# A change to a kernel

A Trainium2 kernel in raw Bass. Each change is traced through the code before it is run; then its result is given, and at the end why.

## The inputs

The reference program's inputs, by name, type and shape:

~~~text
x: float32 [1250, 512]
src: int32 [40000]
dst: int32 [40000]
edge_attr_20: float32 [40000, 20]
edge_attr_3: float32 [40000, 3]
edge_weight: float32 [40000]
L0_gnn_W1: float32 [512, 512]
L0_gnn_b1: float32 [512]
L0_gnn_W2: float32 [512, 512]
L0_gnn_b2: float32 [512]
L1_gnn_W_self1: float32 [512, 512]
L1_gnn_W_neigh1: float32 [512, 512]
L1_gnn_b1: float32 [512]
L1_gnn_W_self2: float32 [512, 512]
L1_gnn_W_neigh2: float32 [512, 512]
L1_gnn_b2: float32 [512]
L2_gnn_W: float32 [512, 512]
L2_gnn_bias: float32 [512]
L3_gnn_W_in2f_s: float32 [128, 128]
L3_gnn_W_in2f_v: float32 [128, 128]
L3_gnn_Wf1: float32 [20, 128]
L3_gnn_bf1: float32 [128]
L3_gnn_Wf2: float32 [128, 768]
L3_gnn_bf2: float32 [768]
L3_gnn_W1_s: float32 [256, 128]
L3_gnn_W1_v: float32 [256, 128]
L3_gnn_W2_s: float32 [128, 128]
L3_gnn_W2_v: float32 [128, 128]
~~~

## The kernel

This version passes the check below. Parts that the changes do not touch are left out, as marked.

~~~python
import math
from contextlib import ExitStack
import numpy as np
import concourse.bass as bass
from concourse import mybir
P = 128
N, D, E = 1250, 512, 40000
NT = (N + P - 1) // P
TAIL = N - (NT - 1) * P
KT = D // P
PIECES = [(0, 512), (512, 512), (1024, N - 1024)]
EP, EJ = 125, 320
LJ = 32
PAIR, SRC = 0, 1
BUCKETS = [NT * NT, NT]
AB = 4
PAIR_CHUNKS = 2 * AB * math.ceil((E + NT * NT * (P - 1)) // P / (2 * AB))
GROUP = 4
USED = (E + NT * (P - 1)) // P
FOURS = math.ceil((USED - 3 * NT) / 4)
LISTS = [(4, FOURS, 0), (2, NT, 80), (1, NT, 96)]
assert FOURS <= 80 and FOURS * 4 + NT * 3 >= USED and NT % 2 == 0
EMPTY = USED
SRC_CHUNKS = 8 * math.ceil((EMPTY + GROUP) / 8)
CHUNKS = [PAIR_CHUNKS, SRC_CHUNKS]
GROUPS = FOURS + NT // 2 + math.ceil(NT / GROUP)
def items_of(g):
    if g < FOURS:
        return [(g, 0, 4)]
    if g < FOURS + NT // 2:
        return [(LISTS[1][2] + 2 * (g - FOURS) + k, 2 * k, 2) for k in range(2)]
    one = GROUP * (g - FOURS - NT // 2)
    return [(LISTS[2][2] + one + k, k, 1) for k in range(min(GROUP, NT - one))]
def items_before(g):
    return sum(len(items_of(k)) for k in range(g)) if isinstance(g, int) else g
def chunks_of(g):
    return sum(n for _, _, n in items_of(g)) if isinstance(g, int) else GROUP
def loads_in(i, s):
    return sum(len(items_of(2 * k + s)) for k in range(i + 1)) if isinstance(i, int) else i + 1
LOOP_TO = (FOURS - 2) // 2
assert 2 * (LOOP_TO - 1) + 3 < FOURS
BLOCKS_J = EJ // LJ
PERM_BLOCKS = [1, 4, 6, 8]
DMA_BLOCKS = [t for t in range(BLOCKS_J) if t not in PERM_BLOCKS]
DMA_COLS = [t * LJ + c for t in DMA_BLOCKS for c in range(LJ)]
PERM_COLS = [j for j in range(EJ) if j // LJ not in DMA_BLOCKS]
PARTS_W = 3
FIELDS = 2 + PARTS_W
RING = 4
HALF_B = 5
STEP = 4
PERM_LAG = 3
PERM_FROM = 2 * LJ // STEP + PERM_LAG
LATE = EJ // STEP - PERM_FROM + 2 * PERM_LAG
LAST = 16
PAIR_COLS, SRC_COLS = 4, 32
STAGED = 4
BURST = 8
FILL = SRC_CHUNKS // 8
assert SRC_CHUNKS % FILL == 0
C_ONE, C_Y, C_R, C_SRC, C_DST = 20, 21, 24, 25, 26
ATT = 21
SIDE = C_DST - ATT
PRODUCTS = 6
AW_COLS = (NT - 1) * N + NT * P
MSG = 8 * P
Y0 = float(1.0 / np.sqrt(4.0 * np.pi))
Y1_SCALE = float(np.sqrt(3.0 / (4.0 * np.pi)))
EPS = 1e-5
STAGES = [("l0_xT", NT), ("l0_up", NT), ("l0_agg", 12), ("l0_down", NT),
# ... lines 71 to 73 left out
NB = 8
def build(nc, x, src, dst, edge_attr_20, edge_attr_3, edge_weight,
# ... lines 76 to 78 left out
    ALU, ACT, AX = mybir.AluOpType, mybir.ActivationFunctionType, mybir.AxisListType
    ds = bass.ds
    pair_table = nc.dram_tensor("pair_table", [P * PAIR_CHUNKS, PAIR_COLS], f32, kind="Internal").ap()
    src_table = nc.dram_tensor("src_table", [P * SRC_CHUNKS, SRC_COLS], f32, kind="Internal").ap()
    records = nc.dram_tensor("records", [EP, EJ * SRC_COLS], f32, kind="Internal").ap()
    z_table = nc.dram_tensor("z_table", [N, D], f32, kind="Internal").ap()
    ctx = ExitStack()
    with ctx:
        def sb(name, shape, dt=f32):
            return ctx.enter_context(nc.sbuf_tensor(name, shape, dt))
        def sem(name):
            return ctx.enter_context(nc.semaphore(name))
        adj_t = sb("adj_t", [P, 2 * AW_COLS])
        adj = adj_t[:, :].rearrange("p (k n) -> p k n", k=2)
        with nc.sbuf_tensor("dense", [P, NT * D + 2 * KT * N], f32) as dense:
            pass
        dense_r = sb("dense_r", [P, NT * D + 2 * KT * N], f32r)
        xb = dense[:, 0:NT * D].rearrange("p (t n) -> p t n", t=NT)
        T1 = dense[:, NT * D:NT * D + KT * N].rearrange("p (k n) -> p k n", k=KT)
        T2 = dense[:, NT * D + KT * N:NT * D + 2 * KT * N].rearrange("p (k n) -> p k n", k=KT)
        xa_t = sb("xa", [P, NT * D])
# ... lines 100 to 102 left out
        PAIR_AT = 7168
# ... lines 104 to 128 left out
        def carve(parts, n, dt=f32):
            words = n if dt != bf16 else (n + 1) // 2
            v = adj_t[0:parts, at[0]:at[0] + words]
            at[0] += words
            return v if dt == f32 else v.bitcast(dt)
# ... lines 134 to 157 left out
        CLEAR_FROM, CLEAR_TO = 6500, EJ * BUCKETS[PAIR] // 2
# ... lines 159 to 171 left out
        assert KT * N <= 5000
        xT0 = adj_t[:, 0:KT * N].rearrange("p (k n) -> p k n", k=KT)
        at[0] = 0
        agg = carve(P, NT * MSG)
        zg = carve(P, 2 * GROUP * D).rearrange("p (s c n) -> p s c n", s=2, c=GROUP)
        recg = carve(P, 2 * GROUP * SRC_COLS).rearrange("p (s c w) -> p s c w", s=2, c=GROUP)
        side = carve(P, 2 * GROUP * SIDE).rearrange("p (s c w) -> p s c w", s=2, c=GROUP)
        dsti = carve(P, 2 * GROUP, i32).rearrange("p (s c) -> p s c", s=2)
        msg = carve(P, GROUP * (MSG + P)).rearrange("p (c n) -> p c n", c=GROUP)
        h32 = carve(P, D)
        att = carve(P, 2 * GROUP * PRODUCTS * ATT, bf16).rearrange("p (s c k w) -> p s c k w", s=2, c=GROUP, k=PRODUCTS)
        att_rest = carve(P, GROUP * ATT).rearrange("p (c w) -> p c w", c=GROUP)
        fT = carve(PRODUCTS * ATT, 2 * D, bf16).rearrange("p (s n) -> p s n", s=2)
        identb = carve(P, P, bf16)
        sp = carve(P, D)
        vy = carve(P, GROUP * P).rearrange("p (c n) -> p c n", c=GROUP)
        oh = carve(P, GROUP * P).rearrange("p (c n) -> p c n", c=GROUP)
        aT = carve(P, 2 * MSG).rearrange("p (s m n) -> p s m n", s=2, m=8)
        wf2_hi, wf2_lo = [dense_r[:, NT * D + 2 * N + k * D:NT * D + 2 * N + (k + 1) * D] for k in range(2)]
        h_hi, h_lo = [dense_r[:, NT * D + KT * N + 2 * k * D:NT * D + KT * N + 2 * (k + 1) * D].rearrange("p (s n) -> p s n", s=2) for k in range(2)]
        ones_r = dense_r[:, NT * D + 3 * N:NT * D + 3 * N + P]
        bf2_r = dense_r[:, NT * D + 3 * N + P:NT * D + 3 * N + P + D]
        svT = T1[:, 1, 0:2 * P].rearrange("p (s n) -> p s n", s=2)
        w1vT = aT[:, 0, 0:2, :]
        assert at[0] <= 2 * AW_COLS
        wl = wring[:, :, :, :].rearrange("p a b c -> p (a b c)")
        wl_at = [0]
        def wcarve(parts, n, dt=f32):
            words = n if dt != bf16 else n // 2
            v = wl[0:parts, wl_at[0]:wl_at[0] + words]
            wl_at[0] += words
            return v if dt == f32 else v.bitcast(dt)
        in_w = wcarve(P, 2 * P).rearrange("p (k n) -> p k n", k=2)
        w1s = wcarve(P, 2 * P).rearrange("p (k n) -> p k n", k=2)
        w1v = wcarve(P, 2 * P).rearrange("p (k n) -> p k n", k=2)
        w2sv = wcarve(P, 2 * P).rearrange("p (k n) -> p k n", k=2)
        wf1_f = wcarve(PRODUCTS * ATT, P)
        wf1_h = wcarve(PRODUCTS * ATT, P, bf16)
        wf1_sb = wcarve(PRODUCTS * ATT, P, bf16)
        part_w = wcarve(PRODUCTS * ATT, 4)
        wf2_sb = wcarve(P, D)
        bf2_f = wcarve(P, D)
        bf2_t = wcarve(P, D)
        bf2_lo = wcarve(P, D)
        half_t = wcarve(P, 1)
        stat = ybuf[:, 0:2 * NT].rearrange("p (k t) -> p k t", k=2)
        wf2_raw = T1[:, 0, 0:D]
        ps = [ctx.enter_context(nc.psum_tensor(f"ps{i}", [P, 512], f32)) for i in range(6)]
        ps67 = ctx.enter_context(nc.psum_tensor("ps67", [P, 1024], f32))
# ... lines 221 to 252 left out
        sq_ready, norm_ready = sem("sq_ready"), sem("norm_ready")
        var_ready, std_ready = sem("var_ready"), sem("std_ready")
        pair_rec_ready = sem("pair_rec_ready")
        ones_ready = sem("ones_ready")
# ... lines 257 to 260 left out
        loops_out = sem("loops_out")
        sel_ready = sem("sel_ready")
        selw_ready = sem("selw_ready")
        blk_done, blk_added = sem("blk_done"), sem("blk_added")
        full = sem("full")
        done = {name: sem("done_" + name) for name, _ in STAGES}
        w_in = [sem(f"w_in{k}") for k in range(2)]
        bias_in, b1_in = sem("bias_in"), sem("b1_in")
        z_out = sem("z_out")
        l3w_in, l3w_ready = sem("l3w_in"), sem("l3w_ready")
        in_w_ready = sem("in_w_ready")
        rec_in = [sem(f"rec_in{k}") for k in range(2)]
        z_in = [[sem(f"z_in{s}{c}") for c in range(GROUP)] for s in range(2)]
        dsti_ready, att_step, side_ready = sem("dsti_ready"), sem("att_step"), sem("side_ready")
        fT_done, fT_ready, u_done, sp_ready, h_ready = sem("fT_done"), sem("fT_ready"), sem("u_done"), sem("sp_ready"), sem("h_ready")
        hi_ready, lo_ready = sem("hi_ready"), sem("lo_ready")
        sp_chain = sem("sp_chain")
        vy_first, vy_chain = sem("vy_first"), sem("vy_chain")
        oh_ready = sem("oh_ready")
        filt_done, msg_a, msg_ready, cmul_ready = sem("filt_done"), sem("msg_a"), sem("msg_ready"), sem("cmul_ready")
        scat_chunk = sem("scat_chunk")
        agg_added = sem("agg_added")
        agg_zero = sem("agg_zero")
        t_done, aT_ready, sv_done, svT_ready, o_done, o_read = sem("t_done"), sem("aT_ready"), sem("sv_done"), sem("svT_ready"), sem("o_done"), sem("o_read")
        act_sv, v_done = sem("act_sv"), sem("v_done")
        wT_done, wT_copied, w12_done, w12_ready = sem("wT_done"), sem("wT_copied"), sem("w12_done"), sem("w12_ready")
        y_ready, out_done = sem("y_ready"), sem("out_done")
        def wait_alone(eng, s, value):
            eng.wait_ge(s, value).then_inc(tick, 1)
        class Chain:
            def __init__(self, eng, s):
                self.eng, self.s, self.n = eng, s, 0
            def __call__(self, ins):
                self.n += 1
                ins.then_inc(self.s, 1)
                self.eng.wait_ge(self.s, self.n)
        first = {}
        total = 0
        for name, count in STAGES:
            first[name] = total
            total += count
        place = [(name, k) for name, count in STAGES for k in range(count)]
        def rows_of(t):
            return P if t < NT - 1 else TAIL
        PAIR_SCATTERED = 16 * len(DMA_COLS) // 2
        SRC_SCATTERED = 16 * EJ // 2
        AB_IT = PAIR_CHUNKS // (2 * AB)
        L3_LOADS = 8 + 2 * PRODUCTS
        block = ctx.enter_context(nc.Block())
        @block.sync
        def _(sp_eng):
# ... lines 312 to 365 left out
            def load_group(i, s):
                g = 2 * i + s
                if not isinstance(i, int) or i > 0:
                    wait_alone(sp_eng, att_step, 4 * (g - 1))
                    wait_alone(sp_eng, side_ready, g - 1)
                    wait_alone(sp_eng, dsti_ready, g - 1)
                for slot, c, n in items_of(g) if isinstance(g, int) else [(g, 0, GROUP)]:
                    at = sp_eng.value_load(src_at[0:1, ds(slot, 1)], min_val=0, max_val=EMPTY * SRC_COLS)
                    sp_eng.dma_start(recg[:, s, c:c + n, :].rearrange("p c w -> p (c w)"),
                                     tsrc[:, ds(at, n * SRC_COLS)]).then_inc(rec_in[s], 16)
# ... lines 376 to 386 left out
            for t in range(NT):
                sp_eng.wait_ge(y_ready, t + 1)
                sp_eng.dma_start(out[t * P:t * P + rows_of(t), :], xa[0:rows_of(t), t, :]).then_inc(out_done, 16)
            sp_eng.wait_ge(out_done, 16 * NT)
        @block.gpsimd
        def _(pool):
            g = nc.gpsimd
            link = Chain(pool, gchain)
            link(g.memset(window[:, :], 0.0))
            link(g.memset(window[:, LJ - 1:LJ], 1.0))
# ... lines 397 to 418 left out
            g.memset(rec0[:, :, C_ONE:C_ONE + 1], 1.0).then_inc(recs_ready, 1)
            pool.wait_ge(pair_rec_ready, 2)
            pool.wait_ge(filled, 16 * (2 + SRC_CHUNKS // FILL))
            for q, j in enumerate(DMA_COLS):
                m, k = q // (2 * BURST), (q // BURST) % 2
                if j % LJ == 0:
                    pool.wait_ge(rows_ready[PAIR], DMA_BLOCKS.index(j // LJ) + 1)
                if q % BURST == 0 and m > 0:
                    pool.wait_ge(pair_scat[k], 16 * BURST * m)
                g.indirect_dma_start(out=pair_table, out_offset=bass.IndirectOffsetOnAxis(ap=rows_i[PAIR][0:EP, j:j + 1].bitcast(u32), axis=0),
                                     in_=pair_rec[:, j, :], in_offset=None).then_inc(pair_scat[k], 16)
            def stage(i, k):
                j = i * (2 * STAGED) + k * STAGED
                pool.dma_start(st_rec[0:EP, k, :], records[:, ds(j * SRC_COLS, STAGED * SRC_COLS)]).then_inc(st_load[k], 16)
                g.tensor_copy(st_idx[0:EP, k, :], rows_i[SRC][0:EP, ds(j, STAGED)]).then_inc(staged, 1)
            def scatter(i, k):
                wait_alone(pool, staged, 2 * i + k + 1)
                wait_alone(pool, st_load[k], 16 * (i + 1))
                for c in range(STAGED):
                    g.indirect_dma_start(out=src_table, out_offset=bass.IndirectOffsetOnAxis(ap=st_idx[0:EP, k, c:c + 1].bitcast(u32), axis=0),
                                         in_=st_rec[0:EP, k, c * SRC_COLS:(c + 1) * SRC_COLS], in_offset=None).then_inc(src_scat[k], 16)
            def turn(i):
                for k in range(2):
                    if not isinstance(i, int) or i > 0:
                        wait_alone(pool, src_scat[k], 16 * STAGED * i)
                    stage(i, k)
                    scatter(i, k)
            pool.wait_ge(rows_ready[SRC], BLOCKS_J)
            pool.wait_ge(rec_out, 16)
            turn(0)
            with pool.Fori(1, EJ // (2 * STAGED)) as i:
                turn(i)
            def split(i, s):
                gi = 2 * i + s
                wait_alone(pool, rec_in[s], 16 * loads_in(i, s))
                if not (isinstance(gi, int) and gi < 2):
                    wait_alone(pool, fT_done, gi - 1)
                x, parts = recg[:, s, :, 0:ATT], att[:, s, :, :, :]
                g.tensor_copy(parts[:, :, 0:3, :], x.unsqueeze(2).to_broadcast([P, GROUP, 3, ATT])).then_inc(att_step, 1)
                wait_alone(pool, att_step, 4 * gi + 1)
                g.tensor_tensor(att_rest, x, parts[:, :, 0, :], ALU.subtract).then_inc(att_step, 1)
                wait_alone(pool, att_step, 4 * gi + 2)
                g.tensor_copy(parts[:, :, 3:5, :], att_rest.unsqueeze(2).to_broadcast([P, GROUP, 2, ATT])).then_inc(att_step, 1)
                wait_alone(pool, att_step, 4 * gi + 3)
                g.tensor_tensor(parts[:, :, 5, :], att_rest, parts[:, :, 3, :], ALU.subtract).then_inc(att_step, 1)
            def gather(i, s, c):
                gi = 2 * i + s
                n = GROUP * gi + c
                if c == 0:
                    wait_alone(pool, rec_in[s], 16 * loads_in(i, s))
                    if not (isinstance(gi, int) and gi < 2):
                        wait_alone(pool, msg_ready, GROUP * (gi - 1))
                        wait_alone(pool, cmul_ready, GROUP * (gi - 1))
                    g.tensor_copy(side[:, s, :, :], recg[:, s, :, ATT:ATT + SIDE]).then_inc(side_ready, 1)
                    g.tensor_copy(dsti[:, s, :], recg[:, s, :, C_DST]).then_inc(dsti_ready, 1)
                    wait_alone(pool, dsti_ready, gi + 1)
                    if isinstance(gi, int) and gi == 0:
                        pool.wait_ge(z_out, 16 * NT)
                if not (isinstance(n, int) and n < 2 * GROUP):
                    wait_alone(pool, msg_ready, n - 2 * GROUP + 1)
                g.indirect_dma_start(out=zg[:, s, c, :], out_offset=None, in_=z_table,
                                     in_offset=bass.IndirectOffsetOnAxis(ap=dsti[:, s, c:c + 1].bitcast(u32), axis=0)).then_inc(z_in[s][c], 16)
            def hidden_lo(i, s):
                gi = 2 * i + s
                wait_alone(pool, hi_ready, gi + 1)
                if not (isinstance(gi, int) and gi < 2):
                    wait_alone(pool, filt_done, GROUP * (gi - 1))
                g.tensor_tensor(h_lo[:, s, :], h32, h_hi[:, s, :], ALU.subtract).then_inc(lo_ready, 1)
            def group(i, s, one=True, two=True):
                nxt = (i, 1) if s == 0 else (i + 1, 0)
                if two:
                    split(i + 1, s)
                if one:
                    count = chunks_of(2 * i + s + 1)
                    gather(*nxt, 0)
                    gather(*nxt, 1)
                    hidden_lo(*nxt)
                    for c in range(2, count):
                        gather(*nxt, c)
            pool.wait_ge(full, first["l2_agg"] + NT)
            g.memset(agg, 0.0).then_inc(agg_zero, 1)
            split(0, 0)
            split(0, 1)
            for c in range(GROUP):
                gather(0, 0, c)
            hidden_lo(0, 0)
            group(0, 0)
            group(0, 1)
            with pool.Fori(1, LOOP_TO) as i:
                group(i, 0)
                group(i, 1)
            for k in range(2 * LOOP_TO, GROUPS):
                group(k // 2, k % 2, one=k + 1 < GROUPS, two=k + 2 < GROUPS)
        @block.tensor
        def _(pe):
            mm = nc.tensor.matmul
            def bank_for(name, k):
                n = first[name] + k
                if n >= NB:
                    before, kb = place[n - NB]
                    pe.wait_ge(done[before], kb + 1)
                return bank[n % NB]
            def agg_T(name, feats, ready, k_of):
                for m in range(KT):
                    for q, (c0, w) in enumerate(PIECES):
                        b = bank_for(name, m * 3 + q)
                        for t in range(NT):
                            if m == 0 and q == 0 and ready is not None:
                                pe.wait_ge(ready, t + 1)
                            last = mm(b[:, 0:w], feats[:, t, m * P:(m + 1) * P], adj[:, k_of, t * N + c0:t * N + c0 + w],
                                      start=t == 0, stop=t == NT - 1)
                        last.then_inc(full, 1)
            def transposed(name, feats, ready):
                for t in range(NT):
                    b, r = bank_for(name, t), rows_of(t)
                    if ready is not None:
                        pe.wait_ge(ready, t + 1)
                    for m in range(KT):
                        last = nc.tensor.transpose(b[:, m * P:m * P + r], feats[0:r, t, m * P:(m + 1) * P], ident[0:r, 0:r])
                    last.then_inc(full, 1)
            def rows_product(name, parts):
                for t in range(NT):
                    b, r = bank_for(name, t), rows_of(t)
                    for a, (lhs, w) in enumerate(parts):
                        for k in range(KT):
                            last = mm(b[0:r, :], lhs[:, k, t * P:t * P + r], w[:, k, :], start=a == 0 and k == 0,
                                      stop=a == len(parts) - 1 and k == KT - 1)
                    last.then_inc(full, 1)
# ... lines 547 to 551 left out
            def at_block(s, t):
                n = HALF_B if s == PAIR else BLOCKS_J
                return bases[s][t // n][:, t % n * BUCKETS[s]:(t % n + 1) * BUCKETS[s]]
            def count_pairs():
                B = BUCKETS[PAIR]
                W = HALF_B * B
                for t in range(BLOCKS_J):
                    b, c0 = counts[t // HALF_B], t % HALF_B * B
                    if t % HALF_B == 0:
                        mm(b[0:LJ, 0:W], zeros_w[0:EP, 0:LJ], zeros_w[0:EP, 0:W], start=True, stop=False)
                    pe.wait_ge(ind_ready[PAIR], t + 1)
                    for j in range(LJ):
                        mm(b[0:LJ, c0:c0 + B], window[0:EP, LJ - 1 - j:2 * LJ - 1 - j], ind[PAIR][:, t * LJ + j, :], start=False, stop=False)
                    if t % HALF_B == HALF_B - 1:
                        mm(b[0:LJ, 0:W], zeros_w[0:EP, 0:LJ], zeros_w[0:EP, 0:W], start=False, stop=True).then_inc(cnt_done[PAIR], 1)
            def column_bases(s):
                B = BUCKETS[s]
                pe.wait_ge(cnt_sb_ready[s], 2 - s)
                for t in range(BLOCKS_J):
                    for t2 in range(t + 1):
                        lhs = tri2[:, :] if t2 == t else onesb[0:LJ, 0:2 * LJ]
                        mm(at_block(s, t)[0:2 * LJ, :], lhs, cnt_sb[s][:, t2 * B:(t2 + 1) * B], start=t2 == 0, stop=t2 == t)
                for t in range(BLOCKS_J):
                    last = mm(totals[s], onesb[0:LJ, :], cnt_sb[s][:, t * B:(t + 1) * B], start=t == 0, stop=t == BLOCKS_J - 1)
                last.then_inc(base_done[s], 1)
            def pair_places(n):
                B = BUCKETS[PAIR]
                b, t, j = bank[4 + n % 2], n * STEP // LJ, n * STEP % LJ
                if n >= 2:
                    pe.wait_ge(pos_read[PAIR], n - 1)
                mm(b[0:EP, 0:STEP * B], trib[0:EP, 0:EP], ind[PAIR][:, n * STEP:(n + 1) * STEP, :].rearrange("p a b -> p (a b)"), start=True, stop=False)
                for c in range(STEP):
                    col = ident2[:, j + c:j + c + 1].to_broadcast([2 * LJ, EP])
                    last = mm(b[0:EP, c * B:(c + 1) * B], col, base_parts[0:2 * LJ, t * B:(t + 1) * B], start=False, stop=c == STEP - 1)
                last.then_inc(pos_done[PAIR], 1)
            def src_places(t):
                b = bank[4 + t % 2]
                if t >= 2:
                    pe.wait_ge(pos_read[SRC], t - 1)
                mm(b[0:EP, 0:LJ * NT], trib[0:EP, 0:EP], ind[SRC][:, t * LJ:(t + 1) * LJ, :].rearrange("p a b -> p (a b)"), start=True, stop=False)
                pe.wait_ge(mask_made, t + 1)
                mm(b[0:EP, 0:LJ * NT], onesb[0:2 * LJ, 0:EP], base_mask[:, t % 2, :, :].rearrange("p j b -> p (j b)"), start=False, stop=True).then_inc(pos_done[SRC], 1)
            def chunk_places():
                tiles = math.ceil(PAIR_CHUNKS / P)
                pe.wait_ge(offs_ready, tiles)
                for t in range(tiles):
                    last = mm(bank[3][0:1, t * P:(t + 1) * P], offcol[:, t:t + 1], ident[:, :], start=True, stop=True)
                last.then_inc(off_done, 1)
            def permute(count):
                for q in range(turned[0], min(turned[0] + count, len(PERM_COLS))):
                    r = q % RING
                    pe.wait_ge(hi_made, q + 1)
                    pe.wait_ge(scaled_made, q + 1)
                    for k in range(FIELDS):
                        last = mm(fields[k][:, 0:PAIR_CHUNKS], scaled[0:EP, r, k, :], oh_hi[0:EP, r, :],
                                  start=q == 0 and k < 3, stop=q == len(PERM_COLS) - 1 and k != 2 and k != 3)
                    last.then_inc(perm_step, 1)
                    turned[0] = q + 1
            def x_transposed(t):
                b, r = bank[2], rows_of(t)
                if t == 0:
                    pe.wait_ge(x_in, 33)
                if t >= 1:
                    pe.wait_ge(done["l0_xT"], t)
                for m in range(KT):
                    last = nc.tensor.transpose(b[:, m * P:m * P + r], xa[0:r, t, m * P:(m + 1) * P], ident[0:r, 0:r])
                last.then_inc(full, 1)
            def x_up(t):
                b, r = bank[3], rows_of(t)
                if t == 0:
                    pe.wait_ge(w_in[0], 16)
                pe.wait_ge(done["l0_xT"], t + 1)
                if t >= 1:
                    pe.wait_ge(done["l0_up"], t)
                for k in range(KT):
                    last = mm(b[0:r, :], xT0[:, k, t * P:t * P + r], wring[:, 0, k, :], start=k == 0, stop=k == KT - 1)
                last.then_inc(full, 1)
# ... lines 629 to 651 left out
            def blocks(i, h):
                for c in range(h * AB, (h + 1) * AB):
                    n = i * (2 * AB) + c
                    if c == h * AB and not (isinstance(i, int) and i == 0):
                        pe.wait_ge(blk_added, n - AB)
                    pe.wait_ge(selw_ready, n + 1)
                    mm(bank[c][:, 0:P], sel_b[:, c, 0, :], sel_b[:, c, 1, :], start=True, stop=True)
                    mm(bank[c][:, P:2 * P], sel_f[:, c, 0, :], sel_f[:, c, 1, :], start=True, stop=True).then_inc(blk_done, 1)
# ... lines 660 to 722 left out
            def attrs_T(i, s):
                gi = 2 * i + s
                pe.wait_ge(att_step, 4 * gi + 4)
                if not (isinstance(i, int) and gi == 0):
                    pe.wait_ge(fT_ready, gi)
                for c in range(GROUP):
                    last = nc.tensor.transpose(fT_bank[:, c * P:(c + 1) * P], att[:, s, c, :, :].rearrange("p k w -> p (k w)"), identb)
                last.then_inc(fT_done, 1)
            def filter_in(i, s):
                gi = 2 * i + s
                pe.wait_ge(fT_ready, gi + 1)
                if not (isinstance(i, int) and gi == 0):
                    pe.wait_ge(h_ready, gi)
                mm(bU, wf1_sb, fT[:, s, :], start=True, stop=True).then_inc(u_done, 1)
            def filter_out(i, s, c):
                n = GROUP * (2 * i + s) + c
                if c == 0:
                    pe.wait_ge(hi_ready, 2 * i + s + 1)
                    pe.wait_ge(lo_ready, 2 * i + s + 1)
                if not (isinstance(n, int) and n < GROUP):
                    pe.wait_ge(msg_ready, n - GROUP + 1)
                e = slice(c * P, (c + 1) * P)
                mm(bW[c], h_hi[:, s, e], wf2_hi, start=True, stop=False)
                mm(bW[c], h_hi[:, s, e], wf2_lo, start=False, stop=False)
                mm(bW[c], h_lo[:, s, e], wf2_hi, start=False, stop=False)
                mm(bW[c], ones_r, bf2_r, start=False, stop=True).then_inc(filt_done, 1)
# ... lines 749 to 762 left out
            def group(i, s, one=True, two=True):
                nxt = (i, 1) if s == 0 else (i + 1, 0)
                count = chunks_of(2 * i + s)
                alone = isinstance(i, int) and 2 * i + s >= FOURS
                if count > 2:
                    filter_out(i, s, 2)
                scatter(i, s, 0)
                if two:
                    attrs_T(i + 1, s)
                if count > 3:
                    filter_out(i, s, 3)
                scatter(i, s, 1)
                if two:
                    filter_in(i + 1, s)
                for c in range(2, count):
                    if one and alone:
                        filter_out(*nxt, c - 2)
                    scatter(i, s, c)
                    if one and not alone:
                        filter_out(*nxt, c - 2)
# ... lines 783 to 807 left out
            def sums_T(t):
                s = t % 2
                if t >= 2:
                    pe.wait_ge(aT_ready, 2 * (t - 1))
                for m in range(8):
                    col = t * MSG + m * P
                    last = nc.tensor.transpose(tbank[s][m // 4][:, (m % 4) * P:(m % 4) * P + P], agg[:, col:col + P], ident[:, :])
                last.then_inc(t_done, 1)
            def mixed(t):
# ... lines 817 to 825 left out
                for m in range(3):
                    for k in range(2):
                        last = mm(obank[s][:, (1 + m) * P:(2 + m) * P], aT[:, s, 2 + 3 * k + m, :], w1v[:, k, :], start=k == 0, stop=k == 1)
                last.then_inc(v_done, 1)
            def outputs(t):
                s = t % 2
                pe.wait_ge(svT_ready, t + 1)
                mm(obank[s][:, 0:P], svT[:, s, :], w2sv[:, 0, :], start=True, stop=True).then_inc(o_done, 1)
# ... lines 834 to 842 left out
        def _(act):
            A = nc.scalar.activation
# ... lines 845 to 852 left out
            def taken(name, k):
                act.wait_ge(full, first[name] + k + 1)
                return bank[(first[name] + k) % NB]
            def copies_T(name, to=T2):
                for t in range(NT):
                    r = rows_of(t)
                    A(to[:, :, t * P:t * P + r], taken(name, t).rearrange("p (k n) -> p k n", k=KT)[:, :, 0:r], ACT.Copy).then_inc(done[name], 1)
            scaled_to = [0]
            def scale(count):
                for q in range(scaled_to[0], min(scaled_to[0] + count, len(PERM_COLS))):
                    r, j = q % RING, PERM_COLS[q]
# ... lines 864 to 875 left out
            act.wait_ge(sq_ready, 1)
            A(tmp_f, tmp_f, ACT.Sqrt).then_inc(norm_ready, 1)
            scale(3)
            for t in range(NT + 1):
# ... lines 880 to 884 left out
                if t:
                    r = rows_of(t - 1)
                    act.wait_ge(full, first["l0_xT"] + 2 * t + (t < NT))
                    A(xa[0:r, t - 1, :], bank[3][0:r, :], ACT.Copy).then_inc(done["l0_up"], 1)
                scale(2)
            scale(len(PERM_COLS))
            def sel_w(i, h):
                for c in range(h * AB, (h + 1) * AB):
                    n = i * (2 * AB) + c
                    act.wait_ge(sel_ready, n + 1)
                    A(sel_f[:, c, 0, :], sel_b[:, c, 0, :], ACT.Copy)
                    A(sel_f[:, c, 1, :], sel_b[:, c, 1, :], ACT.Copy, scale=dense[:, ds(n * PAIR_COLS + (PAIR_AT + 2), 1)]).then_inc(selw_ready, 1)
            for h in range(2):
                sel_w(0, h)
# ... lines 899 to 905 left out
            def roots(a):
                for t in range(NT):
                    r = rows_of(t)
                    act.wait_ge(var_ready, a * NT + t + 1)
                    A(lnt[0:r, 8:9], lnt[0:r, 8:9], ACT.Sqrt).then_inc(std_ready, 1)
            roots(0)
            copies_T("l1_xT")
# ... lines 913 to 925 left out
            def attrs(i, s):
                gi = 2 * i + s
                act.wait_ge(fT_done, gi + 1)
                if not (isinstance(gi, int) and gi < 2):
                    act.wait_ge(u_done, gi - 1)
                A(fT[:, s, :], fT_bank, ACT.Copy).then_inc(fT_ready, 1)
            def softplus_exp(i, s):
                gi = 2 * i + s
                act.wait_ge(u_done, gi + 1)
                if not (isinstance(gi, int) and gi == 0):
                    act.wait_ge(h_ready, gi)
                A(sp, bank[1], ACT.Abs).then_inc(sp_chain, 1)
                act.wait_ge(sp_chain, 2 * gi + 1)
                A(sp, sp, ACT.Exp, scale=-1.0).then_inc(sp_chain, 1)
            def softplus_log(i, s):
                gi = 2 * i + s
                act.wait_ge(sp_chain, 2 * gi + 2)
                A(sp, sp, ACT.Ln, scale=0.5, bias=half_t).then_inc(sp_ready, 1)
            def c_part(i, s, c):
                n = GROUP * (2 * i + s) + c
                act.wait_ge(msg_a, n + 1)
                if not (isinstance(n, int) and n < GROUP):
                    act.wait_ge(scat_chunk, n - GROUP + 1)
                for k in range(3):
                    last = A(msg[:, c, (2 + k) * P:(3 + k) * P], msg[:, c, MSG:MSG + P], ACT.Copy,
                             scale=side[:, s, c, C_Y - ATT + k:C_Y - ATT + k + 1])
                last.then_inc(cmul_ready, 1)
            def hidden_hi(i, s):
                gi = 2 * i + s
                act.wait_ge(h_ready, gi + 1)
                if not (isinstance(gi, int) and gi < 2):
                    act.wait_ge(filt_done, GROUP * (gi - 1))
                A(h_hi[:, s, :], h32, ACT.Copy).then_inc(hi_ready, 1)
            def first_vy(i, s, c):
                n = GROUP * (2 * i + s) + c
                act.wait_ge(z_in[s][c], 16 * (i + 1))
                if c == 0:
                    act.wait_ge(side_ready, 2 * i + s + 1)
                if not (isinstance(n, int) and n < GROUP):
                    act.wait_ge(msg_ready, n - GROUP + 1)
                A(vy[:, c, :], zg[:, s, c, P:2 * P], ACT.Copy, scale=side[:, s, c, C_Y - ATT:C_Y - ATT + 1]).then_inc(vy_first, 1)
            def group(i, s, one=True, two=True):
                nxt = (i, 1) if s == 0 else (i + 1, 0)
                count = chunks_of(2 * i + s)
                first_vy(i, s, 1)
                c_part(i, s, 0)
                if count > 2:
                    first_vy(i, s, 2)
                c_part(i, s, 1)
                if one:
                    hidden_hi(*nxt)
                if two:
                    attrs(i + 1, s)
                if count > 3:
                    first_vy(i, s, 3)
                if count > 2:
                    c_part(i, s, 2)
                if two:
                    softplus_exp(i + 1, s)
                if one:
                    first_vy(*nxt, 0)
                if count > 3:
                    c_part(i, s, 3)
                if two:
                    softplus_log(i + 1, s)
# ... lines 991 to 997 left out
            attrs(0, 1)
            act.wait_ge(w12_done, 1)
            A(w1v, bank[7][:, 0:2 * P].rearrange("p (k n) -> p k n", k=2), ACT.Copy).then_inc(w12_ready, 1)
            hidden_hi(0, 0)
            softplus_exp(0, 1)
            softplus_log(0, 1)
            first_vy(0, 0, 0)
            group(0, 0)
            group(0, 1)
            with act.Fori(1, LOOP_TO) as i:
                group(i, 0)
                group(i, 1)
            for g in range(2 * LOOP_TO, GROUPS):
                group(g // 2, g % 2, one=g + 1 < GROUPS, two=g + 2 < GROUPS)
            def sums(t):
                s = t % 2
                act.wait_ge(t_done, t + 1)
                if t >= 2:
                    act.wait_ge(v_done, t - 1)
                for h in range(2):
                    A(aT[:, s, 4 * h:4 * h + 4, :].rearrange("p m n -> p (m n)"), bank[4 * s + h], ACT.Copy).then_inc(aT_ready, 1)
            def root(t):
                r = rows_of(t)
                act.wait_ge(var_ready, 3 * NT + t + 1)
                link(A(stat[0:r, 1, t:t + 1], stat[0:r, 1, t:t + 1], ACT.Ln))
                A(stat[0:r, 1, t:t + 1], stat[0:r, 1, t:t + 1], ACT.Exp, scale=-0.5).then_inc(std_ready, 1)
            sums(0)
            for t in range(NT):
                s = t % 2
                if t + 1 < NT:
                    sums(t + 1)
                act.wait_ge(sv_done, t + 1)
                if t >= 2:
                    act.wait_ge(svT_ready, t - 1)
                sv = bank[2 + 4 * s]
                spt = sp[:, s * P:(s + 1) * P]
                link(A(spt, sv[:, 0:P], ACT.Abs))
                link(A(spt, spt, ACT.Exp, scale=-1.0))
                A(spt, spt, ACT.Ln, scale=0.5, bias=half_t).then_inc(act_sv, 1)
                if t >= 2:
                    root(t - 2)
            root(NT - 2)
            root(NT - 1)
        @block.vector
        def _(dve):
            v = nc.vector
            link = Chain(dve, chain)
            dve.wait_ge(edges_in, 32)
            for a, tile_f, slot in ((src_i, src_tile, 0), (dst_i, dst_tile, 1)):
                link(v.tensor_scalar(tmp_i, a, 7, None, ALU.arith_shift_right))
# ... lines 1048 to 1060 left out
            def indicators(s, t0, t1):
                j, w, B = slice(t0 * LJ, t1 * LJ), (t1 - t0) * LJ, BUCKETS[s]
                v.tensor_tensor(ind[s][:, j, :], keys[s][:, j].unsqueeze(2).to_broadcast([EP, w, B]),
                                iota[0:EP, 0:B].unsqueeze(1).to_broadcast([EP, w, B]), ALU.is_equal).then_inc(ind_ready[s], 1)
            def bucket_starts(s):
                B, q = BUCKETS[s], 7
                W = BLOCKS_J * B
# ... lines 1068 to 1076 left out
                link(v.tensor_tensor_scan(end_c[:, 0:B], ones_f[:, 0:B], nch_f[:, 0:B], 0.0, ALU.mult, ALU.add))
                link(v.tensor_tensor(start_c[:, 0:B], end_c[:, 0:B], nch_f[:, 0:B], ALU.subtract))
                if s == SRC:
                    link(v.tensor_copy(n_chunks, nch_f[:, 0:B]))
                    link(v.tensor_copy(first_chunk, start_c[:, 0:B]))
                link(v.tensor_scalar(start_c[:, 0:B], start_c[:, 0:B], float(1 << q), None, ALU.mult))
                R = 2 * LJ
# ... lines 1084 to 1090 left out
                v.tensor_copy(base_parts[LJ:R, 0:W], rest[LJ:R, 0:W]).then_inc(base_ready[s], 1)
                v.tensor_tensor(base_parts[0:LJ, 0:W], base_i[0:LJ, 0:W], rest[0:LJ, 0:W], ALU.subtract).then_inc(base_ready[s], 1)
            def chunk_steps():
                for t in range(math.ceil(PAIR_CHUNKS / P)):
                    link(v.tensor_scalar(cmp_w, end_c, chunk_no[:, t:t + 1], None, ALU.is_le))
                    link(v.tensor_tensor(cmp_w, cmp_w, step_w, ALU.mult))
                    v.tensor_reduce(offcol[:, t:t + 1], cmp_w, AX.X, ALU.add).then_inc(offs_ready, 1)
                    dve.wait_ge(offs_ready, t + 1)
            def places(s, n, L):
                B = BUCKETS[s]
                dve.wait_ge(pos_done[s], n + 1)
                if n >= 2:
                    dve.wait_ge(pos_step[s], n - 1)
                pv = prod[n % 2][:, 0:L * B]
                v.tensor_tensor(pv, bank[4 + n % 2][0:EP, 0:L * B],
                                ind[s][:, n * L:(n + 1) * L, :].rearrange("p a b -> p (a b)"), ALU.mult).then_inc(pos_read[s], 1)
                dve.wait_ge(pos_read[s], n + 1)
                v.tensor_reduce(pos_f[:, n * L:(n + 1) * L], pv.rearrange("p (a b) -> p a b", b=B), AX.X, ALU.add).then_inc(pos_step[s], 1)
            def split_places(s, t, by_dma):
                j = slice(t * LJ, (t + 1) * LJ)
                dve.wait_ge(pos_step[s], (t + 1) * (LJ // STEP) if s == PAIR else t + 1)
                link(v.tensor_copy(tmp_i[:, j], pos_f[:, j]))
                link(v.tensor_scalar(tmp2_i[:, j], tmp_i[:, j], P - 1, None, ALU.bitwise_and))
                link(v.tensor_scalar(tmp_i[:, j], tmp_i[:, j], 7, None, ALU.arith_shift_right))
                if by_dma:
                    v.scalar_tensor_tensor(rows_i[s][0:EP, j], tmp2_i[:, j], float(CHUNKS[s]), tmp_i[:, j], ALU.mult, ALU.add).then_inc(rows_ready[s], 1)
                else:
                    link(v.tensor_copy(pos_lo[:, j], tmp2_i[:, j]))
                    link(v.tensor_scalar(tmp_i[:, j], tmp_i[:, j], float(-(PAIR_CHUNKS // 2)), None, ALU.add))
                    link(v.tensor_copy(pos_hi[:, j], tmp_i[:, j]))
# ... lines 1121 to 1134 left out
            def loop_block(t):
                r, c0 = rows_of(t), t * N + t * P
                return adj[0:r, 0, c0:c0 + r], ident[0:r, 0:r]
            def loops_in(t0, t1):
                for t in range(t0, t1):
                    a, i = loop_block(t)
                    link(v.tensor_copy(a, i))
# ... lines 1142 to 1157 left out
            link(v.tensor_copy(w_part[:, 0, :], w_half))
            link(v.tensor_tensor(tmp_f, weight_f, w_part[:, 0, :], ALU.subtract))
            link(v.tensor_copy(w_half, tmp_f))
            link(v.tensor_copy(w_part[:, 1, :], w_half))
            v.tensor_tensor(w_part[:, 2, :], tmp_f, w_part[:, 1, :], ALU.subtract).then_inc(w_parts_ready, 1)
            for n in range(EJ // STEP):
                places(PAIR, n, STEP)
# ... lines 1165 to 1180 left out
            def spread_bases(t):
                if t >= 2:
                    dve.wait_ge(pos_done[SRC], t - 1)
                v.tensor_tensor(base_mask[:, t % 2, :, :], base_parts[0:2 * LJ, t * NT:(t + 1) * NT].unsqueeze(1).to_broadcast([2 * LJ, LJ, NT]),
                                ident2[:, :].unsqueeze(2).to_broadcast([2 * LJ, LJ, NT]), ALU.mult).then_inc(mask_made, 1)
# ... lines 1186 to 1211 left out
            def select(i, c):
                n = i * (2 * AB) + c
                col = n * PAIR_COLS + PAIR_AT
                v.tensor_scalar(sel_b[:, c, 0, :], iotab[:, :], dense[:, ds(col, 1)], None, ALU.is_equal)
                v.tensor_scalar(sel_b[:, c, 1, :], iotab[:, :], dense[:, ds(col + 1, 1)], None, ALU.is_equal).then_inc(sel_ready, 1)
# ... lines 1217 to 1248 left out
            def taken(name, k):
                dve.wait_ge(full, first[name] + k + 1)
                return bank[(first[name] + k) % NB]
            norms = [0]
            def normalise(y, o, r):
                norms[0] += 1
                link(v.bn_stats(lnt[0:r, 0:6], y))
                link(v.bn_aggr(lnt[0:r, 6:8], lnt[0:r, 0:6]))
                v.tensor_scalar(lnt[0:r, 8:9], lnt[0:r, 7:8], EPS, None, ALU.add).then_inc(var_ready, 1)
                dve.wait_ge(std_ready, norms[0])
                link(v.reciprocal(lnt[0:r, 8:9], lnt[0:r, 8:9]))
                return v.tensor_scalar(o, y, lnt[0:r, 6:7], lnt[0:r, 8:9], ALU.subtract, ALU.mult)
# ... lines 1261 to 1273 left out
            def scaled_T(name):
                for m in range(KT):
                    for q, (c0, w) in enumerate(PIECES):
                        v.tensor_tensor(T1[:, m, c0:c0 + w], taken(name, m * 3 + q)[:, 0:w], rdeg[:, c0:c0 + w], ALU.mult).then_inc(done[name], 1)
            def item_table():
                n = len(LISTS) * NT
# ... lines 1280 to 1322 left out
            for q, (c0, w) in enumerate(PIECES):
                link(v.tensor_scalar(rdeg[:, c0:c0 + w], taken("deg", q)[:, 0:w], -1.0, 1.0, ALU.add, ALU.max))
                v.reciprocal(rdeg[:, c0:c0 + w], rdeg[:, c0:c0 + w]).then_inc(done["deg"], 1)
            dve.wait_ge(done["deg"], 3)
            b = taken("slots", 0)
# ... lines 1328 to 1350 left out
            def deinterleave(o, i):
                o = o.rearrange("p (k h f) -> p h f k", k=2, h=2)
                i = i.rearrange("p (h f k) -> p h f k", h=2, k=2)
                for h in range(2):
                    link(v.tensor_copy(o[:, h], i[:, h]))
# ... lines 1356 to 1361 left out
            link(v.tensor_copy(wf1_h, wf1_f))
            link(v.scalar_tensor_tensor(wf1_f, wf1_h, part_w[:, 0:1], wf1_f, ALU.mult, ALU.subtract))
            link(v.tensor_copy(wf1_h, wf1_f))
            link(v.scalar_tensor_tensor(wf1_sb, wf1_h, part_w[:, 2:3], wf1_f, ALU.mult, ALU.subtract))
            deinterleave(wf2_sb, wf2_raw)
            link(v.tensor_copy(wf2_hi, wf2_sb))
            link(v.tensor_tensor(wf2_lo, wf2_sb, wf2_hi, ALU.subtract))
            deinterleave(bf2_f, bf2_t)
            link(v.tensor_scalar(ones_r, pcol[:, :].to_broadcast([P, P]), 2.0, None, ALU.is_lt))
            link(v.tensor_copy(bf2_r, bf2_f))
            link(v.tensor_tensor(bf2_lo, bf2_f, bf2_r, ALU.subtract))
            link(v.tensor_scalar(bf2_lo, bf2_lo, ident[:, 1:2], None, ALU.mult))
            link(v.scalar_tensor_tensor(bf2_r, bf2_r, ident[:, 0:1], bf2_lo, ALU.mult, ALU.add))
            v.memset(stat, 1.0).then_inc(l3w_ready, 1)
            dve.wait_ge(l3w_ready, 2)
            def hidden(i, s):
                gi = 2 * i + s
                dve.wait_ge(sp_ready, gi + 1)
                if not (isinstance(gi, int) and gi == 0):
                    dve.wait_ge(hi_ready, gi)
                    dve.wait_ge(lo_ready, gi)
                v.scalar_tensor_tensor(h32, bank[1], 0.0, sp, ALU.max, ALU.add).then_inc(h_ready, 1)
            def one_hot(i, s, c):
                n = GROUP * (2 * i + s) + c
                if c == 0:
                    dve.wait_ge(side_ready, 2 * i + s + 1)
                if not (isinstance(n, int) and n < GROUP):
                    dve.wait_ge(scat_chunk, n - GROUP + 1)
                v.tensor_scalar(oh[:, c, :], iota[:, :], side[:, s, c, C_SRC - ATT:C_SRC - ATT + 1], side[:, s, c, C_R - ATT:C_R - ATT + 1],
                                ALU.is_equal, ALU.mult).then_inc(oh_ready, 1)
# ... lines 1392 to 1414 left out
            def add_sums(g, k):
                slot, c0, count = items_of(g)[k] if isinstance(g, int) else (g, 0, GROUP)
                off = dve.value_load(src_offs[0:1, ds(slot, 1)], min_val=0, max_val=(NT - 1) * MSG)
                dve.wait_ge(scat_chunk, GROUP * g + c0 + count)
                if isinstance(g, int) and g == 0:
                    dve.wait_ge(agg_zero, 1)
                else:
                    dve.wait_ge(agg_added, items_before(g) + k)
                a = agg[:, ds(off, MSG)]
                v.tensor_tensor(a, a, ps67[:, :], ALU.add).then_inc(agg_added, 1)
            def group(i, s, head=False, tail=False):
                g = 2 * i + s
                ends = {c0 + n: k for k, (_, c0, n) in enumerate(items_of(g))} if isinstance(g, int) else {}
                for c in range(chunks_of(g)):
                    one_hot(i, s, c)
                    messages(i, s, c, nxt=(i if s == 0 else i + 1, 1 - s) if c == 1 and not tail else None)
                    if c == 0 and not head:
                        add_sums(g - 1, len(items_of(g - 1)) - 1 if isinstance(g, int) else 0)
                    if c in ends:
                        add_sums(g, ends[c])
# ... lines 1435 to 1439 left out
                group(i, 1)
            for g in range(2 * LOOP_TO, GROUPS):
                group(g // 2, g % 2, tail=g + 1 == GROUPS)
            add_sums(GROUPS - 1, len(items_of(GROUPS - 1)) - 1)
            def activated(t):
                s = t % 2
                dve.wait_ge(act_sv, t + 1)
                if t >= 2:
                    dve.wait_ge(o_done, t - 1)
                v.scalar_tensor_tensor(svT[:, s, 0:P], bank[2 + 4 * s][:, 0:P], 0.0, sp[:, s * P:(s + 1) * P], ALU.max, ALU.add).then_inc(svT_ready, 1)
            def finish(t):
                s, r = t % 2, rows_of(t)
                dve.wait_ge(o_done, t + 1)
                y, o = xa[0:r, t, :], bank[3 + 4 * s]
                link(v.tensor_tensor(y[:, 0:P], o[0:r, 0:P], y[:, 0:P], ALU.add))
                yv = y[:, P:D].rearrange("p (d i) -> p i d", i=3)
                v.tensor_tensor(yv, o[0:r, P:D].rearrange("p (i d) -> p i d", i=3), yv, ALU.add).then_inc(o_read, 1)
                dve.wait_ge(o_read, t + 1)
                link(v.bn_stats(lnt[0:r, 0:6], y))
                link(v.bn_aggr(stat[0:r, :, t], lnt[0:r, 0:6]))
                v.tensor_scalar(stat[0:r, 1, t:t + 1], stat[0:r, 1, t:t + 1], EPS, None, ALU.add).then_inc(var_ready, 1)
            def normalised(t):
                r = rows_of(t)
                y = xa[0:r, t, :]
                dve.wait_ge(std_ready, 3 * NT + t + 1)
                v.tensor_scalar(y, y, stat[0:r, 0, t:t + 1], stat[0:r, 1, t:t + 1], ALU.subtract, ALU.mult).then_inc(y_ready, 1)
            activated(0)
            for t in range(NT):
                if t + 1 < NT:
                    activated(t + 1)
                finish(t)
                if t:
                    normalised(t - 1)
            normalised(NT - 1)
def kernel(x, src, dst, edge_attr_20, edge_attr_3, edge_weight, L0_gnn_W1, L0_gnn_b1, L0_gnn_W2, L0_gnn_b2,
           L1_gnn_W_self1, L1_gnn_W_neigh1, L1_gnn_b1, L1_gnn_W_self2, L1_gnn_W_neigh2, L1_gnn_b2,
           L2_gnn_W, L2_gnn_bias, L3_gnn_W_in2f_s, L3_gnn_W_in2f_v, L3_gnn_Wf1, L3_gnn_bf1, L3_gnn_Wf2, L3_gnn_bf2,
           L3_gnn_W1_s, L3_gnn_W1_v, L3_gnn_W2_s, L3_gnn_W2_v):
    import concourse.bacc as _bacc
    from concourse.bass_utils import run_bass_kernel_spmd as _run
    given = dict(x=x, src=src, dst=dst, edge_attr_20=edge_attr_20, edge_attr_3=edge_attr_3, edge_weight=edge_weight,
                 l0_w1=L0_gnn_W1, l0_b1=L0_gnn_b1, l0_w2=L0_gnn_W2, l0_b2=L0_gnn_b2,
                 l1_ws1=L1_gnn_W_self1, l1_wn1=L1_gnn_W_neigh1, l1_b1=L1_gnn_b1,
                 l1_ws2=L1_gnn_W_self2, l1_wn2=L1_gnn_W_neigh2, l1_b2=L1_gnn_b2,
                 l2_w=L2_gnn_W, l2_b=L2_gnn_bias, w_in_s=L3_gnn_W_in2f_s, w_in_v=L3_gnn_W_in2f_v,
                 wf1=L3_gnn_Wf1, bf1=L3_gnn_bf1, wf2=L3_gnn_Wf2, bf2=L3_gnn_bf2,
                 w1_s=L3_gnn_W1_s, w1_v=L3_gnn_W1_v, w2_s=L3_gnn_W2_s, w2_v=L3_gnn_W2_v)
    nc = _bacc.Bacc("TRN2", target_bir_lowering=False, num_devices=1)
    arrays, aps = {}, {}
    for name, a in given.items():
        a = np.ascontiguousarray(a)
        arrays["in_" + name] = a
        aps[name] = nc.dram_tensor("in_" + name, a.shape, mybir.dt.from_np(a.dtype), kind="ExternalInput").ap()
    aps["out"] = nc.dram_tensor("out_x", (N, D), mybir.dt.float32, kind="ExternalOutput").ap()
# ... lines 1494 to 1497 left out
~~~

## The check

Each version is built for the chip and then run in the instruction-level simulator with its race detector on. The run must end, and the outputs must be finite and agree with the reference within bounds. A version can fail by a data race, a semaphore race, a deadlock, NaN or inf, wrong values, a read of memory that it has not written, or a refusal by the build. The simulator fills memory that was never written with NaN and refuses most reads of bytes that still belong to an earlier tile.

## Change 1, to the kernel above

~~~diff
--- before.py
+++ after.py
@@ -193,6 +193,7 @@
         bf2_r = dense_r[:, NT * D + 3 * N + P:NT * D + 3 * N + P + D]
         svT = T1[:, 1, 0:2 * P].rearrange("p (s n) -> p s n", s=2)
         w1vT = aT[:, 0, 0:2, :]
+        rstd, rtmp = [T1[:, 1, 2 * P + 16 * k:2 * P + 16 * k + NT] for k in range(2)]
         assert at[0] <= 2 * AW_COLS
         wl = wring[:, :, :, :].rearrange("p a b c -> p (a b c)")
         wl_at = [0]
@@ -282,7 +283,7 @@
         agg_added = sem("agg_added")
         agg_zero = sem("agg_zero")
         t_done, aT_ready, sv_done, svT_ready, o_done, o_read = sem("t_done"), sem("aT_ready"), sem("sv_done"), sem("svT_ready"), sem("o_done"), sem("o_read")
-        act_sv, v_done = sem("act_sv"), sem("v_done")
+        act_sv, v_done, guessed = sem("act_sv"), sem("v_done"), sem("guessed")
         wT_done, wT_copied, w12_done, w12_ready = sem("wT_done"), sem("wT_copied"), sem("w12_done"), sem("w12_ready")
         y_ready, out_done = sem("y_ready"), sem("out_done")
         def wait_alone(eng, s, value):
@@ -509,6 +510,13 @@
                 group(i, 1)
             for k in range(2 * LOOP_TO, GROUPS):
                 group(k // 2, k % 2, one=k + 1 < GROUPS, two=k + 2 < GROUPS)
+            for t in range(NT - 2):
+                pool.wait_ge(guessed, t + 1)
+                r, w = rstd[:, t:t + 1], rtmp[:, t:t + 1]
+                link(g.tensor_tensor(w, r, r, ALU.mult))
+                link(g.tensor_tensor(w, w, stat[:, 1, t:t + 1], ALU.mult))
+                link(g.tensor_scalar(w, w, -0.5, 1.5, ALU.mult, ALU.add))
+                g.tensor_tensor(r, r, w, ALU.mult).then_inc(std_ready, 1)
         @block.tensor
         def _(pe):
             mm = nc.tensor.matmul
@@ -1019,8 +1027,11 @@
             def root(t):
                 r = rows_of(t)
                 act.wait_ge(var_ready, 3 * NT + t + 1)
-                link(A(stat[0:r, 1, t:t + 1], stat[0:r, 1, t:t + 1], ACT.Ln))
-                A(stat[0:r, 1, t:t + 1], stat[0:r, 1, t:t + 1], ACT.Exp, scale=-0.5).then_inc(std_ready, 1)
+                if t < NT - 2:
+                    link(A(rstd[0:r, t:t + 1], stat[0:r, 1, t:t + 1], ACT.Ln))
+                    A(rstd[0:r, t:t + 1], rstd[0:r, t:t + 1], ACT.Exp, scale=-0.5).then_inc(guessed, 1)
+                else:
+                    A(rstd[0:r, t:t + 1], stat[0:r, 1, t:t + 1], ACT.Sqrt).then_inc(std_ready, 1)
             sums(0)
             for t in range(NT):
                 s = t % 2
@@ -1462,7 +1473,9 @@
                 r = rows_of(t)
                 y = xa[0:r, t, :]
                 dve.wait_ge(std_ready, 3 * NT + t + 1)
-                v.tensor_scalar(y, y, stat[0:r, 0, t:t + 1], stat[0:r, 1, t:t + 1], ALU.subtract, ALU.mult).then_inc(y_ready, 1)
+                if t >= NT - 2:
+                    link(v.reciprocal(rstd[0:r, t:t + 1], rstd[0:r, t:t + 1]))
+                v.tensor_scalar(y, y, stat[0:r, 0, t:t + 1], rstd[0:r, t:t + 1], ALU.subtract, ALU.mult).then_inc(y_ready, 1)
             activated(0)
             for t in range(NT):
                 if t + 1 < NT:
~~~

### Trace

1. The hunks in order.
 - Hunk 1: two views, `rstd` at T1[:, 1, 256:266] and `rtmp` at T1[:, 1, 272:282]. 16 * k keeps them apart, and NT = 10.
 - Hunk 2: a new semaphore, `guessed`.
 - Hunk 3: at the end of the gpsimd program, a loop over t = 0..7. It waits on `guessed`, runs four ops on `rstd`, `rtmp` and `stat`, and the last op increments `std_ready`.
 - Hunk 4: ScalarE `root(t)`. For t < 8 it runs Ln and Exp into `rstd` and increments `guessed`. For t = 8 and 9 it runs Sqrt into `rstd` and increments `std_ready`.
 - Hunk 5: `normalised(t)` on VectorE. It adds a linked reciprocal for t = 8 and 9, and the scale comes from `rstd` instead of `stat`.

2. Do the new views overlap live bytes? T1 begins at word NT*D = 5120 of `dense`, and row 1 begins N = 1250 words later. `svT` takes words 0..255 of that row, `rstd` 256..265 and `rtmp` 272..281. `wf2_hi` begins at NT*D + 2*N, which is row 2. `ones_r` begins at 3*N and `bf2_r` at 3*N + P, row 3. `h_hi` begins at NT*D + KT*N, which is T2. `wf2_raw` is words 0..511 of row 0. Nothing printed for layer 3 touches row 1 beyond word 255. Earlier layers use T1 as a feature buffer, and those readers precede the layer 3 edge phase whose sums feed these variances. The views reuse existing space, so no tensor grows.

3. Are all bytes written before they are read?
 - For t < 8, rows_of(t) = 128. Ln therefore writes rstd[0:128, t] under that name, Exp rewrites it in place, and gpsimd reads the full 128 rows.
 - For t = 8, r = 128. For t = 9, TAIL = 1250 - 9*128 = 98. Sqrt writes 98 rows, and the reciprocal and tensor_scalar read the same 98.
 - `rtmp` is written by the first product before the later ops use it.
 - stat[:, 1, t] with t < 8 is written on all 128 rows by `finish(t)`.
 No unwritten byte is read.

4. Are the operands legal? All are fp32 SBUF columns starting at partition 0, and gpsimd touches no PSUM. The two-input products have both inputs starting in the same quadrant. `tensor_scalar(w, w, -0.5, 1.5, ALU.mult, ALU.add)` uses immediates. Whether one more semaphore still fits under the limit depends on declarations left out, so no refusal is inferred from it.

5. Is the arithmetic right? For t < 8, r0 is exp(-0.5 ln v) and the update is r*(1.5 - 0.5*v*r*r), one Newton step for v^-0.5. For t = 8 and 9, Sqrt followed by reciprocal gives the same quantity. stat[:, 1, t] keeps the variance plus EPS and is no longer overwritten, which the gpsimd read needs. Correctly ordered values agree.

6. Are the chains inside each engine ordered? On ScalarE, `link(A(rstd..., ACT.Ln))` waits before Exp. On gpsimd, each of the first three ops is linked and waited on, so each of w's read-after-write steps is closed. The eight-core warning in the Trainium skill's GPSIMD page is also covered, as each core reads its own partitions and a wait is present anyway. r is read by the last op after `guessed` t + 1, and its write follows in the same instruction. On VectorE the reciprocal is linked before its use as a pointer scalar. That is the case for which the Trainium skill's VectorE page demands a semaphore, and `link` provides it.

7. Does gpsimd see `stat` after its writer? `finish(t)` increments `var_ready`, ScalarE waits for 3*NT + t + 1 before Ln, and Exp increments `guessed`, which gpsimd awaits. That path is transitive. `guessed` has a single incrementer, ScalarE, in order, so its count identifies t.

8. Now `std_ready`. Before the change ScalarE made every increment, so a count of 30 + t + 1 meant roots 0..t. Now gpsimd makes increments for t = 0..7 and ScalarE for t = 8 and 9. Question: can ScalarE's increment for t = 8 arrive before gpsimd's for t = 7?

9. First trips. VectorE runs, in each trip, `activated(t+1)`, `finish(t)`, `normalised(t-1)`. At t = 1, `normalised(0)` waits for std_ready >= 31. ScalarE's `root(0)` leads to guessed = 1, and gpsimd gives std_ready = 31. `root(8)` needs var_ready 39, which `finish(8)` provides much later, so only gpsimd's increment can meet it. Middle trip t = 4: `normalised(3)` waits for 34, with the same argument. At t = 7, `normalised(6)` waits for 37 before `finish(8)` has been issued, so `root(8)` still cannot run. These waits have one possible source.

10. Trip t = 8: `finish(8)` makes var_ready 39, then `normalised(7)` waits for std_ready >= 38. ScalarE at its t = 9 runs `root(7)`, whose Exp increments `guessed` to 8, and then goes straight to `root(NT - 2)`. That root waits only on `act.wait_ge(var_ready, 3 * NT + t + 1)`, here 39, which may already be present. Its Sqrt increments `std_ready`. Meanwhile gpsimd needs four dependent instructions after guessed = 8 before its own eighth increment. No line makes ScalarE wait on gpsimd.

11. Hence with gpsimd at seven increments, 37, ScalarE's Sqrt can bring the value to 38. `dve.wait_ge(std_ready, 38)` is then met while gpsimd is still reading and rewriting rstd[:, 7]. `normalised(7)` would read an unordered column. `normalised(8)`, waiting for 39, has the same weakness: `root(9)` is released by `finish(9)`, which comes before it, so two ScalarE increments plus seven from gpsimd make 39. Only `normalised(9)`, at 40, needs all ten.

12. Could something close this indirectly? `normalised(7)` is the only consumer of gpsimd's t = 7 update and it stands after `finish(8)`, so `root(8)` is never held behind it. A table switch may slow the Sqrt, but delay is not an order.

13. Could it hang instead? Ten increments follow the first 30, and all waits are at most 40. `guessed` reaches 8 for eight waits. No cycle exists.

14. Weighing: views, coverage, arithmetic and the chains hold. The certain defect is the shared `std_ready` count from two unordered engines, first at `normalised(7)`. The unordered read of rstd[:, 7] is its consequence on some schedules, whereas the ambiguous wait exists on every schedule. The version is expected to be rejected for a semaphore race, with a data race on `rstd` the second possibility.

Verdict before the run: it fails with a semaphore race (chance of passing: 6 in 100).

### Result

The version failed with a semaphore race.

~~~text
SemaphoreRace: Activation (I-8195) increments semaphore 152:std_ready from 38 to 39 and is not ordered after DVE (I-12187)'s wait for it >= 38, which can be met by Pool (I-1879) (incremented it to 38) and also by this update: on hardware the wait may pass after either.
~~~

## Trying a fix

Steps 10 and 11 found it: `root(8)`'s Activation increment, seen from 38 to 39, is unordered against the Pool increments behind `normalised(7)`'s DVE wait for `std_ready` >= 38. Only ScalarE's increments need delaying, so `root` must wait for the preceding count.

~~~diff
--- before.py
+++ after.py
@@ -1032,4 +1032,5 @@
                     A(rstd[0:r, t:t + 1], rstd[0:r, t:t + 1], ACT.Exp, scale=-0.5).then_inc(guessed, 1)
                 else:
+                    act.wait_ge(std_ready, 3 * NT + t)
                     A(rstd[0:r, t:t + 1], stat[0:r, 1, t:t + 1], ACT.Sqrt).then_inc(std_ready, 1)
             sums(0)
~~~

The Sqrt for t = 8 now waits for 38, which only all eight Pool increments can supply, and t = 9 waits for 39. Both ScalarE increments then follow the ones counted by the waits for 38 and 39. No cycle appears: Pool needs only `guessed` = 8, issued by `root(7)` beforehand. No semaphore or space is added. The remaining risk is a fault around the new views resting on left-out lines, which looks small. Chance of passing: 92 in 100.

The patched version passed the check.

The pass confirms that waiting for `3 * NT + t` before each Sqrt closes the race; the patched version was not run on a chip. It cures the fault and keeps the whole change. It gives up the overlap of the t = 8 Sqrt with Pool's last refinements, although their columns differ. The forecast's "Both ScalarE increments then follow" is inexact: the wait for 39 counts the t = 8 increment, and only the t = 9 one follows.

## Why change 1 failed

The rule, from the check's list and the message: for a wait for at least a count, an increment that it did not count, but by which it can also be met, must be ordered after the wait or after the increments that it counted. Before the change ScalarE alone incremented `std_ready`, in order, so each count named one root.

A chip could be harmed: engines synchronize only through semaphores (the Trainium skill's architecture page), so VectorE could read `rstd[:, 7]` while Pool still refines it. How far the values would move was not run.

The trace in hindsight. Steps 8 to 12 decided it, and they hold: the run names just the wait that they single out. Step 11 takes the Sqrt before Pool's eighth update; in the run Pool came first, which is the same race seen from the other side.

Step 2's claim that earlier readers of T1 are finished, and step 6's for ScalarE, whose `link` is defined in unprinted lines, rest on left-out code; step 4 left the semaphore limit open. The patched version keeps the views, the chains and the semaphore `guessed` and passes, which settles these doubts for the check.

Step 11's second place, `normalised(8)`, is the same fault. The one added line mends it too, since it stands before both Sqrts.

To carry over. When a change moves some increments of a counted semaphore to another engine, test for each wait whether an increment of either engine that is meant for a later count can make up the count before the intended one arrives.
